# Source-degree counting moved wholly into the first layer's visits, inverse square root taken before the second layer, and a fourth PSUM bank for the count blocks

A Trainium2 kernel in raw Bass, reviewed for correctness before it was run.

## The reference

~~~python
import numpy as np
import jax
import jax.numpy as jnp
def _softmax(x, axis=-1):
    return jax.nn.softmax(x, axis=axis)
def _gelu(x):
    return jax.nn.gelu(x, approximate=True)
def _silu(x):
    return jax.nn.silu(x)
def _sigmoid(x):
    return jax.nn.sigmoid(x)
def _layernorm(x, axis=-1, eps=1e-05):
    m = jnp.mean(x, axis=axis, keepdims=True)
    v = jnp.var(x, axis=axis, keepdims=True)
    return (x - m) / jnp.sqrt(v + eps)
def _scatter_add(tgt, idx, src, axis=0):
    return tgt.at[idx].add(src)
def _segment_sum(src, seg, n):
    return jax.ops.segment_sum(src, seg, n)
kernel_name = 'mk_gnn_resnorm_d2_gnn_r8_44e15b'
def setup_inputs(seed: int=0):
    np.random.seed(seed)
    _w = jnp.asarray
    def _rec_inputs():
        import jax
        import jax.numpy as jnp
        _gk = jax.random.key(seed)
        x = -0.000202 + 1 * jax.random.normal(jax.random.fold_in(_gk, 1), (6250, 128), jnp.float32)
        src = jax.random.randint(jax.random.fold_in(_gk, 2), (100000,), 0, 6250, jnp.int32)
        dst = jnp.minimum((6250 * jax.random.uniform(jax.random.fold_in(_gk, 3), (100000,)) ** 2.0).astype(jnp.int32), 49999)
        _o = jnp.argsort(dst, stable=True)
        src = src[_o]
        dst = dst[_o]
        edge_type_8 = jax.random.randint(jax.random.fold_in(_gk, 12), (100000,), 0, 8, jnp.int32)
        return (x, src, dst, edge_type_8)
    x, src, dst, edge_type_8 = _rec_inputs()
    def _L0_gnn_setup():
        import jax, jax.numpy as jnp
        import numpy as np
        N, E = (6250, 100000)
        IN, HID, R, B, L = (128, 128, 8, 4, 3)
        EPS = 1e-05
        def _rgcn_conv(x, src, dst, etype, bases_l, comp_l, root_l, bias_l):
            weight = jnp.einsum('rb,bio->rio', comp_l, bases_l)
            h = jnp.einsum('ni,rio->nro', x, weight)
            msg = h[src, etype]
            seg = dst * R + etype
            cnt = jax.ops.segment_sum(jnp.ones((msg.shape[0],), dtype=x.dtype), seg, num_segments=N * R)
            norm = 1.0 / jnp.maximum(cnt[seg], 1.0)
            agg = jax.ops.segment_sum(msg * norm[:, None], dst, num_segments=N)
            return agg + x @ root_l + bias_l
        def _batch_norm(x, w, b):
            m = x.mean(axis=0)
            v = x.var(axis=0)
            return (x - m) * jax.lax.rsqrt(v + EPS) * w + b
        key = jax.random.key(seed)
        ks = jax.random.split(key, 8)
        x = jax.random.normal(ks[0], (N, IN), dtype=jnp.float32)
        edge_index = jax.random.randint(ks[1], (2, E), 0, N, dtype=jnp.int32)
        edge_type = jax.random.randint(ks[2], (E,), 0, R, dtype=jnp.int32)
        bases = jax.random.normal(ks[3], (L, B, IN, HID), dtype=jnp.float32) * 0.05
        comp = jax.random.normal(ks[4], (L, R, B), dtype=jnp.float32) * 0.3
        root = jax.random.normal(ks[5], (L, IN, HID), dtype=jnp.float32) * 0.05
        bias = jax.random.normal(ks[6], (L, HID), dtype=jnp.float32) * 0.01
        bn_weight = 1.0 + 0.1 * jax.random.normal(ks[7], (L - 1, HID), dtype=jnp.float32)
        bn_bias = jnp.zeros((L - 1, HID), dtype=jnp.float32)
        return dict(x=x, edge_index=edge_index, edge_type=edge_type, bases=bases, comp=comp, root=root, bias=bias, bn_weight=bn_weight, bn_bias=bn_bias)
    _L0_gnn_all = _L0_gnn_setup()
    _L0_gnn_in = {k: v for k, v in _L0_gnn_all.items() if k in ('bases', 'comp', 'root', 'bias', 'bn_weight', 'bn_bias')}
    del _L0_gnn_all
    def _L1_gnn_setup():
        import jax, jax.numpy as jnp
        import numpy as np
        NUM_LAYERS = 3
        key = jax.random.key(seed)
        k1, k2, k3, k4, k5, k6 = jax.random.split(key, 6)
        N, E, IN, H, OUT = (12500, 200000, 128, 64, 128)
        x = jax.random.normal(k1, (N, IN), dtype=jnp.float32)
        edge_index = jax.random.randint(k2, (2, E), 0, N, dtype=jnp.int64)
        W_in = jax.random.normal(k3, (IN, H), dtype=jnp.float32) / np.sqrt(IN)
        b_in = jax.random.normal(k4, (H,), dtype=jnp.float32) * 0.01
        W_out = jax.random.normal(k5, (H, OUT), dtype=jnp.float32) / np.sqrt(H)
        b_out = jax.random.normal(k6, (OUT,), dtype=jnp.float32) * 0.01
        return {'x': x, 'edge_index': edge_index, 'W_in': W_in, 'b_in': b_in, 'W_out': W_out, 'b_out': b_out}
    _L1_gnn_all = _L1_gnn_setup()
    _L1_gnn_in = {k: v for k, v in _L1_gnn_all.items() if k in ('W_in', 'b_in', 'W_out', 'b_out')}
    del _L1_gnn_all
    return {'x': x, 'src': src, 'dst': dst, 'edge_type_8': edge_type_8, 'L0_gnn_bases': _L0_gnn_in['bases'], 'L0_gnn_comp': _L0_gnn_in['comp'], 'L0_gnn_root': _L0_gnn_in['root'], 'L0_gnn_bias': _L0_gnn_in['bias'], 'L0_gnn_bn_weight': _L0_gnn_in['bn_weight'], 'L0_gnn_bn_bias': _L0_gnn_in['bn_bias'], 'L1_gnn_W_in': _L1_gnn_in['W_in'], 'L1_gnn_b_in': _L1_gnn_in['b_in'], 'L1_gnn_W_out': _L1_gnn_in['W_out'], 'L1_gnn_b_out': _L1_gnn_in['b_out']}
def reference(x, src, dst, edge_type_8, L0_gnn_bases, L0_gnn_comp, L0_gnn_root, L0_gnn_bias, L0_gnn_bn_weight, L0_gnn_bn_bias, L1_gnn_W_in, L1_gnn_b_in, L1_gnn_W_out, L1_gnn_b_out):
    import jax
    import jax.numpy as jnp
    def _L0_gnn_ref(x, edge_index, edge_type, bases, comp, root, bias, bn_weight, bn_bias):
        import jax, jax.numpy as jnp
        import numpy as np
        N, E = (6250, 100000)
        IN, HID, R, B, L = (128, 128, 8, 4, 3)
        EPS = 1e-05
        def _rgcn_conv(x, src, dst, etype, bases_l, comp_l, root_l, bias_l):
            weight = jnp.einsum('rb,bio->rio', comp_l, bases_l)
            h = jnp.einsum('ni,rio->nro', x, weight)
            msg = h[src, etype]
            seg = dst * R + etype
            cnt = jax.ops.segment_sum(jnp.ones((msg.shape[0],), dtype=x.dtype), seg, num_segments=N * R)
            norm = 1.0 / jnp.maximum(cnt[seg], 1.0)
            agg = jax.ops.segment_sum(msg * norm[:, None], dst, num_segments=N)
            return agg + x @ root_l + bias_l
        def _batch_norm(x, w, b):
            m = x.mean(axis=0)
            v = x.var(axis=0)
            return (x - m) * jax.lax.rsqrt(v + EPS) * w + b
        src, dst = (edge_index[0], edge_index[1])
        for l in range(L - 1):
            x = _rgcn_conv(x, src, dst, edge_type, bases[l], comp[l], root[l], bias[l])
            x = _batch_norm(x, bn_weight[l], bn_bias[l])
            x = jax.nn.relu(x)
        x = _rgcn_conv(x, src, dst, edge_type, bases[L - 1], comp[L - 1], root[L - 1], bias[L - 1])
        return x
    def _L1_gnn_ref(x, edge_index, W_in, b_in, W_out, b_out):
        import jax, jax.numpy as jnp
        import numpy as np
        NUM_LAYERS = 3
        N = x.shape[0]
        row, col = (edge_index[0], edge_index[1])
        h = x @ W_in + b_in
        deg = jax.ops.segment_sum(jnp.ones(row.shape[0], dtype=h.dtype), row, num_segments=N)
        deg_inv_sqrt = jnp.where(deg > 0, jax.lax.rsqrt(jnp.maximum(deg, 1.0)) * jnp.where(deg > 0, 1.0, 0.0), 0.0)
        edge_weight = deg_inv_sqrt[row] * deg_inv_sqrt[col]
        acc = h
        cur = h
        for _ in range(NUM_LAYERS):
            msgs = cur[col] * edge_weight[:, None]
            cur = jax.ops.segment_sum(msgs, row, num_segments=N)
            acc = acc + cur
        final = acc / (NUM_LAYERS + 1)
        return final @ W_out + b_out
    edge_index = jnp.stack([src, dst])
    x = _layernorm(x + _L0_gnn_ref(x, edge_index, edge_type_8, L0_gnn_bases, L0_gnn_comp, L0_gnn_root, L0_gnn_bias, L0_gnn_bn_weight, L0_gnn_bn_bias), axis=-1)
    x = _layernorm(x + _L1_gnn_ref(x, edge_index, L1_gnn_W_in, L1_gnn_b_in, L1_gnn_W_out, L1_gnn_b_out), axis=-1)
    return x
_drawn_inputs = setup_inputs
def setup_inputs(seed=0):
    import zlib
    import numpy as np
    out = dict(_drawn_inputs(seed))
    spreads = {'L0_gnn_bn_bias': (0.0, 0.1)}
    factors = {'L0_gnn_bias': 4.851, 'L1_gnn_b_in': 4.345, 'L1_gnn_b_out': 5.283}
    for name, (base, spread) in spreads.items():
        noise = np.random.default_rng([zlib.crc32(name.encode()), seed]).standard_normal(out[name].shape)
        drawn = base * np.exp(spread * noise) if base else spread * noise
        out[name] = jnp.asarray(drawn.astype(out[name].dtype))
    for name, factor in factors.items():
        out[name] = (out[name] * factor).astype(out[name].dtype)
    return out
~~~

## The kernel before

This version passed the check below.

Parts that the change does not touch are left out, as marked.

~~~python
from contextlib import ExitStack
import numpy as np
import concourse.bass as bass
from concourse import mybir
ALU = mybir.AluOpType
ACT = mybir.ActivationFunctionType
F32 = mybir.dt.float32
F16 = mybir.dt.float16
BF16 = mybir.dt.bfloat16
I32 = mybir.dt.int32
N, E, D, H = 6250, 100000, 128, 64
R, BASES, LAYERS, HOPS = 8, 4, 3, 3
EPS = 1e-5
BW = 512
NB = -(-N // BW)
NP = NB * BW
NBLK = -(-N // 128)
NROW = NBLK * 128
LAST = N - (NBLK - 1) * 128
EP, EC = 125, 800
assert EP * EC == E
CH = 4
HI = BW // 128
NODST = 1048576.0
NET = -(-E // 128)
NV = NET + NBLK - 1
VB = 7
NVP = CH * -(-NV // CH)
NQ = NVP // CH
NVW = -(-NQ // 2)
NETP = NVP - NBLK + 1
MV = 16
SV = 16
W2 = 256
BANKS = (0, 1, 2, 3)
DG = 8
LAG = 3
COLS = 64 * 128
SU = 16
SH = SU // 2
EMPTY = 2048
NSI = EC // SU
PAD = 8
SORT = 1024
LEVELS = SORT.bit_length() - 1
DUMMIES = NB * (PAD - 1)
CHUNKS = -(-(EC + DUMMIES) // PAD)
LIST_TILES = -(-(E + EP * DUMMIES) // 128)
LT = -(-LIST_TILES // 128)
LIST_ROWS = LT * 128 * 128 // PAD
DST_BITS, LOW_BITS = 13, 9
KEY = 1 << 30
GROUP_BITS, TYPE_BITS = 13, 3
NO_GROUP = 2.0 ** 65
BIG = 4096.0
PLAN = tuple(range(4, 4 + 9 * 10, 10))
NO_DST = (1 << DST_BITS) - 1
NO_KEY = 384.0
CELL_STEP = 64
NCELL = NB * NBLK
PERIOD = 16
NF = (LIST_TILES - 1) // PERIOD
CELLS_UP = 128 * -(-NCELL // 128)
CK = CELLS_UP // 128
NM = LIST_TILES + NCELL - 1
NMP = 4 * -(-NM // 4)
MT = -(-NM // 128)
MW = (512, 512, NMP - 1024)
ROUND = 16
NPK = -(-NM // ROUND)
SEG = NPK * ROUND
NSLOT = NCELL + NF + 4
TRASH = NCELL + NF
DR = 12
SR = 12
KR = 4
HB = 7
HG = NBLK // HB
RING = 4
XR = 4
PARTS = 3 * H
LASTW = 128
EXTRA_END = -(-NF // HG)
assert N - (NB - 1) * BW <= LASTW and NBLK == HB * HG and EXTRA_END + 2 < NB and NMP <= 1536
assert LAYERS * NQ // 6 >= EC // DG and NV % 2 == 0 and NVP <= 128 * VB
assert EC + DUMMIES <= SORT and N <= NO_DST and BW == 1 << LOW_BITS and NBLK < CELL_STEP
assert R == 1 << TYPE_BITS and N <= 1 << GROUP_BITS and EC % SU == 0 and NBLK <= 64
def build(nc, x, src, dst, etype, bases, comp, root, bias, bn_w, bn_b, w_in, b_in, w_out, b_out, out):
    with ExitStack() as ctx:
        def sb(name, shape, dt=F32):
            return ctx.enter_context(nc.sbuf_tensor(name, shape, dt))
        def sem(name):
            return ctx.enter_context(nc.semaphore(name))
        def dram(name, shape, dt=F32):
            return nc.dram_tensor(name, shape, dt).ap()
        msg_table = dram("msg_table", (NROW * R, D))
        edge_rows = dram("edge_rows", (E, 2))
        visit_rows = dram("visit_rows", (128 * NETP, 3))
        placed_dst = edge_rows[0:E, :]
        key_list = dram("key_list", (LIST_ROWS + EP * CHUNKS, PAD))
        counts_dram = dram("counts", (128, NSLOT * BW), F16)
        inv_sqrt_dram = dram("inv_sqrt", (NROW,))
        xT = sb("xT", [128, NP])
# ... lines 104 to 107 left out
        area = sb("area", [128, 7 * 1024])
        visit_src = sb("visit_src", [128, NVP], I32)
        visit_tile = sb("visit_tile", [128, VB], I32)
        visit_pack = sb("visit_pack", [1, NVW], I32)
        edge_area = sb("edge_area", [128, 6 * EC])
        unsorted = sb("unsorted", [1, 1], I32)
        next_dst = sb("next_dst", [EP, 2], I32)
        bases_sb = sb("bases_sb", [128, BASES, D])
        comp_sb = sb("comp_sb", [128, LAYERS * R * BASES])
        root_sb = sb("root_sb", [128, LAYERS, D])
        bias_sb = sb("bias_sb", [128, LAYERS])
        bn_sb = sb("bn_sb", [128, 2, LAYERS - 1])
        w_in_sb = sb("w_in_sb", [128, 2 * H])
        w_out_sb = sb("w_out_sb", [2 * H, D])
# ... lines 122 to 127 left out
        shares = sb("shares", [EP, 2, 2, R])
        iota_rows = sb("iota_rows", [128, VB])
        iota16 = sb("iota16", [128, BW], F16)
        ident = sb("ident", [128, 128])
# ... lines 132 to 135 left out
        earlier = sb("earlier", [128, 128])
        zeros16 = sb("zeros16", [128, BW], F16)
        eps = sb("eps", [128, 1])
        stage_addr = sb("stage_addr", [EP, SU], I32)
# ... lines 140 to 196 left out
        AT = 6 * EC
        DHOT = NBLK + 1 + 128
# ... lines 199 to 217 left out
        AT = 64 * CK
# ... lines 219 to 232 left out
        AT = DR * 64
# ... lines 234 to 251 left out
        psum = ctx.enter_context(nc.psum_tensor("psum", [128, 8, 512], F32))
# ... lines 253 to 307 left out
        NXT = -(-NBLK // 4)
        CONSTANTS = 17
        EMPTY_PER = (128 * NETP - E) // 32
        assert 32 * EMPTY_PER == 128 * NETP - E
        EMPTY_OUT = 32
        PARAMS = 8 + LAYERS + 2 * (LAYERS - 1)
        blocks_of = [range(4 * m, min(4 * m + 4, NBLK)) for m in range(NXT)]
        def blocks_built(k, c=0):
            return NM * (NQ * (k - 1) + c) // (2 * NQ)
        def built(k, c):
            return range(blocks_built(k, c), blocks_built(k, c + 1)) if k else range(0)
        def chunk_number(hop, w, g=0):
            return (NB * hop + w) * HG + g
        def extra_of(w, g):
            n = HG * (w - 1) + g
            return n if 0 <= n < NF else None
        def group_end(m):
            return min((m + 1) * HB * 128 - 1, NP - 1) // BW + 1
        def cols_of(w):
            return BW if w < NB - 1 else LASTW
        def visits(k, v=0):
            return NV * k + v
        def visit_loads(k, v):
            return 16 * (visits(k, v) // MV + 1)
        def pairs(k, q=0):
            return NV // 2 * k + q
        def degree_batch(k, c):
            n, rest = divmod(NQ * k + c, 6)
            return n if rest == 0 and n < EC // DG else None
        def chunk_of(c):
            return range(CH * c, min(CH * c + CH, NV))
        def pairs_of(c):
            return range(CH // 2 * c, min(CH // 2 * c + CH // 2, NV // 2))
        def pair_column(pack, q):
            by = 6 * (q % 4) - 7
            return ((pack << -by) if by < 0 else (pack >> by)) & (COLS - 128)
        def apart(engine):
            engine.sem_inc(passed, 1)
        block = ctx.enter_context(nc.Block())
        @block.sync
        def _(sp):
            sp.dma_start(bases_sb[:, :, :], bases[0].rearrange("b i o -> i b o")).then_inc(bases_in, 16)
            sp.dma_start(comp_sb[:, :], comp.rearrange("(a l) r b -> a (l r b)", a=1).to_broadcast([128, LAYERS * R * BASES])).then_inc(bases_in, 16)
            sp.dma_start(dst_i, dst.rearrange("(p c) -> p c", p=EP)).then_inc(edges_in, 16)
            sp.dma_start(type_i, etype.rearrange("(p c) -> p c", p=EP)).then_inc(edges_in, 16)
            sp.dma_start(next_dst[0:EP - 1, :], dst[EC:E].rearrange("(p c) -> p c", c=EC)[:, 0:2]).then_inc(edges_in, 16)
            sp.dma_start(src_i, src.rearrange("(p c) -> p c", p=EP)).then_inc(edges_in, 16)
# ... lines 355 to 361 left out
            sp.dma_start(root_sb[:, :, :], root.rearrange("l i o -> i l o")).then_inc(params_in, 16)
            for layer in range(LAYERS):
                sp.dma_start(bias_sb[:, layer:layer + 1], bias[layer].rearrange("(o a) -> o a", a=1)).then_inc(params_in, 16)
            for layer in range(LAYERS - 1):
                sp.dma_start(bn_sb[:, 0, layer:layer + 1], bn_w[layer].rearrange("(o a) -> o a", a=1)).then_inc(params_in, 16)
                sp.dma_start(bn_sb[:, 1, layer:layer + 1], bn_b[layer].rearrange("(o a) -> o a", a=1)).then_inc(params_in, 16)
# ... lines 368 to 381 left out
            def store_blocks(k):
                for m in range(blocks_built(k), blocks_built(k + 1)):
                    sp.wait_ge(block_kept, m + 1)
                    at = sp.value_load(store_at[0:1, m:m + 1], min_val=0, max_val=(NSLOT - 1) * BW)
                    sp.dma_start(counts_dram[:, bass.ds(at, BW)], kept[:, m % KR, :]).then_inc(block_stored[m % KR], 16)
            table(0)
            sp.wait_ge(keys_written, 16 * CHUNKS)
            sp.wait_ge(x_turned, NXT)
            sp.dma_start(list_rows, key_list[0:LIST_ROWS, :].rearrange("(j p n) w -> p j (n w)", j=LT, p=128)).then_inc(list_in, 16)
            for layer in range(1, LAYERS):
# ... lines 392 to 400 left out
                store_blocks(layer)
            sp.wait_ge(deg_done, 1)
            sp.dma_start(inv_sqrt_dram.rearrange("(b n) -> b n", b=NBLK), deg_out).then_inc(deg_out_s, 16)
            sp.wait_ge(scale_clear, 1)
            for r in range(KR):
                sp.wait_ge(block_stored[r], 16 * len(range(r, NM, KR)))
            sp.wait_ge(deg_out_s, 16)
            def load_scale():
# ... lines 409 to 440 left out
        def _(pool):
# ... lines 442 to 449 left out
            g.memset(ident16[:, :], 0.0).then_inc(constants, 1)
            g.memset(zeros16[:, :], 0.0).then_inc(constants, 1)
            g.memset(eps[:, :], EPS).then_inc(constants, 1)
            g.memset(mean_w[:, :], 1.0 / D).then_inc(constants, 1)
            g.iota(iota[:, :], [[1, BW]], base=0, channel_multiplier=0, allow_small_or_imprecise_dtypes=True).then_inc(constants, 1)
            g.iota(iota16[:, :], [[1, BW]], base=0, channel_multiplier=0, allow_small_or_imprecise_dtypes=True).then_inc(constants, 1)
            g.memset(carry16[:, :], 0.0).then_inc(constants, 1)
            g.iota(iota_rows[:, :], [[128, VB]], base=0, channel_multiplier=1, allow_small_or_imprecise_dtypes=True).then_inc(constants, 1)
            g.iota(iota_visit[:, :], [[1, NVP]], base=0, channel_multiplier=0, allow_small_or_imprecise_dtypes=True).then_inc(constants, 1)
            pool.wait_ge(constants, 12)
            for m in (ident, ident16, carry16[:, 128:256]):
# ... lines 461 to 469 left out
            def place_dst(n):
                def turn(i, peeled=False):
                    for h in range(2):
                        if not peeled:
                            pool.wait_ge(written_dst[h], 16 * SH * i + 16 * SH * NSI * n)
                        here = slice(h * SH, (h + 1) * SH)
                        g.tensor_copy(stage_addr[:, here], address[:, bass.ds(SU * i + h * SH, SH)]).then_inc(placing, 1)
                        g.tensor_copy(stage_pay[:, here, :], payload[:, bass.ds(SU * i + h * SH, SH), :]).then_inc(placing, 1)
                        pool.wait_ge(placing, 4 * i + 2 * h + 2 + 4 * NSI * n)
                        apart(pool)
                        for c in range(h * SH, (h + 1) * SH):
                            g.indirect_dma_start(out=placed_dst, out_offset=bass.IndirectOffsetOnAxis(ap=stage_addr[:, c:c + 1], axis=0),
                                                 in_=stage_pay[:, c, :], in_offset=None).then_inc(written_dst[h], 16)
                turn(0, peeled=True)
                with pool.Fori(1, NSI) as i:
                    turn(i)
            def visit(k):
                if k == 0:
                    pool.wait_ge(visits_ready, 1)
                for v in range(NV):
                    n = visits(k, v)
                    if n >= MV:
                        pool.wait_ge(visit_summed, n - MV + 1)
                    g.indirect_dma_start(out=msg[:, n % MV, :], out_offset=None, in_=msg_table,
                                         in_offset=bass.IndirectOffsetOnAxis(ap=visit_src[:, v:v + 1], axis=0)).then_inc(visit_in[n % MV], 16)
            def load_tiles():
                pool.wait_ge(tiles_planned, 1)
                for j in range(MT):
                    g.indirect_dma_start(out=tile_keys[:, 128 * j:128 * j + 128], out_offset=None,
                                         in_=key_list[0:LIST_ROWS, :].rearrange("(t n) w -> t (n w)", n=128 // PAD),
                                         in_offset=bass.IndirectOffsetOnAxis(ap=tile_of[:, j:j + 1], axis=0)).then_inc(rows_of_tiles_in, 16)
            pool.wait_ge(empty_out, EMPTY_OUT)
            pool.wait_ge(plan_ready, 1)
# ... lines 503 to 512 left out
            pool.wait_ge(rows_out, 16)
            for j in range(VB):
                g.indirect_dma_start(out=runs[:, j, :, :].rearrange("p e w -> p (e w)"), out_offset=None,
                                     in_=visit_rows.rearrange("(t e) w -> t (e w)", e=128),
                                     in_offset=bass.IndirectOffsetOnAxis(ap=visit_tile[:, j:j + 1], axis=0)).then_inc(tiles_in, 16)
            for k in range(LAYERS):
                for s in range(4):
                    pool.wait_ge(table_out[s], 16 * len(range(s, NBLK * (k + 1), 4)))
                visit(k)
                if k == 0:
                    load_tiles()
        @block.scalar
        def _(act):
            a = nc.scalar
            def build(k):
                first, last = blocks_built(k), blocks_built(k + 1)
                for m in range(first, last):
                    act.wait_ge(block_carried, m + 1)
                    if m >= KR:
                        act.wait_ge(block_stored[m % KR], 16 * (m // KR))
                    a.copy(kept[:, m % KR, :], psum[:, 4 + m % 3, :]).then_inc(block_kept, 1)
            def table(layer):
                for nb in range(NBLK):
                    n = NBLK * layer + nb
                    act.wait_ge(table_mm, n + 1)
                    if n >= 4:
                        act.wait_ge(table_out[n % 4], 16 * (n // 4))
                    if layer == 0:
                        a.copy(table_stage[:, n % 4, 512:1024], psum[:, 2 * (n % 3) + 1, :])
                    a.copy(table_stage[:, n % 4, 0:512], psum[:, 2 * (n % 3), :]).then_inc(table_act, 1)
            def root_part(layer):
                for c in range(NB):
                    act.wait_ge(root_mm, NB * layer + c + 1)
                    a.activation(agg[:, chunk[c]], psum[:, c % 6, :], ACT.Identity, bias=bias_sb[:, layer:layer + 1]).then_inc(root_kept, 1)
            act.wait_ge(params_in, 16 * PARAMS)
            act.wait_ge(constants, CONSTANTS)
            for m in range(NXT):
                act.wait_ge(x_turned, m + 1)
                w = len(blocks_of[m]) * 128 if m < NXT - 1 else LAST
                a.copy(xT[:, m * BW:m * BW + w], psum[:, m % 4, 0:w]).then_inc(x_kept, 1)
            act.wait_ge(empty_out, EMPTY_OUT)
            table(0)
            root_part(0)
            act.wait_ge(rows_ready, 1)
            act.dma_start(visit_rows[0:E, :].rearrange("(p c) w -> p (c w)", p=EP), edge_words[:, :, :].rearrange("p c w -> p (c w)")).then_inc(rows_out, 16)
            for layer in range(LAYERS):
                if layer == LAYERS - 1:
                    act.wait_ge(deg_ready, 1)
                    a.activation(deg_r, deg_r, ACT.Sqrt).then_inc(root_ready, 1)
                    break
                act.wait_ge(var_ready, layer + 1)
                a.activation(affine[:, 0:1], moments[:, 1:2], ACT.Sqrt, bias=eps[:, 0:1]).then_inc(std_ready, 1)
                act.wait_ge(affine_ready, layer + 1)
                for c in range(NB):
                    a.activation(cur[:, live[c]], agg[:, live[c]], ACT.Relu, bias=affine[:, 3:4], scale=affine[:, 2:3]).then_inc(act_layer, 1)
                table(layer + 1)
                root_part(layer + 1)
                if layer == 0:
                    act.wait_ge(build_ready, 1)
                build(layer + 1)
            def deviations(n, c):
                act.wait_ge(ln_var, NB * n + c + 1)
                bl = blocks_of[c]
                here = slice(bl[0], bl[-1] + 1)
                a.activation(deviation[:, here], node_moments[:, here, 1], ACT.Sqrt, bias=eps[:, 0:1]).then_inc(ln_std, 1)
            act.wait_ge(deg_out_s, 16)
            for c in range(NB + 3):
                if c < NB:
                    deviations(0, c)
                if 2 <= c < NB + 2:
                    act.wait_ge(ln_back, c - 1)
                    at, w = (c - 2) * BW, len(blocks_of[c - 2]) * 128
                    a.copy(xT[:, at:at + w], psum[:, 4 + c % 2, 0:w]).then_inc(ln_out, 1)
                if c >= 3:
                    at = c - 3
                    act.wait_ge(proj_mm, at + 1)
                    a.activation(cur[0:H, chunk[at]], psum[0:H, 6 + at % 2, :], ACT.Identity, bias=b_in_sb[0:H, 0:1]).then_inc(proj_kept, 1)
                    a.activation(bufD[H:2 * H, chunk[at]], psum[H:2 * H, 6 + at % 2, :], ACT.Identity, bias=b_in_sb[H:2 * H, 0:1]).then_inc(first_kept, 1)
            for hop in range(HOPS):
                for m in range(HG):
                    n = HG * hop + m
                    here = slice(m * HB, m * HB + HB)
                    act.wait_ge(hop_turned, n + 1)
                    if hop and m == 0:
                        act.wait_ge(counts_used, chunk_number(hop, 0))
                    a.copy(parts[:, here, 0:H], psum[:, 4 + m % 4, 0:HB * H].rearrange("p (b n) -> p b n", n=H)).then_inc(hop_kept, 1)
                    act.wait_ge(rest_ready, n + 1)
                    a.copy(parts[:, here, H:2 * H], rest.rearrange("p (b n) -> p b n", n=H)).then_inc(hop_low, 1)
            for c in range(NB):
                act.wait_ge(out_mm, c + 1)
                a.activation(cur[:, chunk[c]], psum[:, c % 8, :], ACT.Identity, bias=b_out_sb[:, 0:1], scale=1.0 / (HOPS + 1)).then_inc(out_biased, 1)
            for c in range(NB):
                deviations(1, c)
        @block.tensor
        def _(pe):
# ... lines 608 to 610 left out
            for m in range(NXT):
                if m >= 4:
                    pe.wait_ge(x_kept, m - 3)
                for j, nb in enumerate(blocks_of[m]):
                    p = 128 if nb < NBLK - 1 else LAST
                    last = t.transpose(psum[:, m % 4, j * 128:j * 128 + p], rows[0:p, nb, :], ident[0:p, 0:p])
                last.then_inc(x_turned, 1)
# ... lines 618 to 648 left out
            def turn_tiles():
                pe.wait_ge(tiles_in, 16 * VB)
                for w in range(3):
                    for j in range(VB):
# ... lines 653 to 723 left out
                                        weights[:, half * 4:half * 4 + 4, :].rearrange("p r d -> p (r d)"), start=True, stop=True)
                    last.then_inc(table_mm, 1)
            def root_product(layer, source):
                pe.wait_ge(table_act, NBLK * (layer + 1))
                if layer:
                    pe.wait_ge(table_dve, NBLK * layer)
                for c in range(NB):
                    if c >= 6:
                        pe.wait_ge(root_kept, NB * layer + c - 5)
                    t.matmul(psum[:, c % 6, :], root_sb[:, layer, :], source[:, chunk[c]], start=True, stop=True).then_inc(root_mm, 1)
            def degree(block, low, **flags):
                return t.matmul(psum[0:NBLK, 7, 0:128], block, low, skip_group_check=True, **flags)
            def visit(k):
                pe.wait_ge(root_kept, NB * (k + 1))
                banks = BANKS
                carry = [None]
                def count_block(m):
                    pe.wait_ge(src_hot_ready, m + 1)
                    if m >= 3:
                        pe.wait_ge(block_kept, m - 2)
                    t.matmul(psum[:, 4 + m % 3, :], dst_hot[:, m % DR, :], src_hot[:, m % SR, :],
                             start=True, stop=False).then_inc(block_summed, 1)
                    if m % ROUND == 0 or carry[0] is None:
                        carry[0] = pe.value_load(carry_pack[0:1, m // ROUND:m // ROUND + 1], min_val=0, max_val=2 ** ROUND - 1)
                    if m == 0:
                        last = t.matmul(psum[:, 4, :], carry16[:, 0:128], zeros16[:, :], start=False, stop=True)
                    else:
                        by = 7 - m % ROUND
                        column = ((carry[0] << by) if by >= 0 else (carry[0] >> -by)) & 128
                        pe.wait_ge(block_kept, m)
                        last = t.matmul(psum[:, 4 + m % 3, :], carry16[:, bass.ds(column, 128)], kept[:, (m - 1) % KR, :], start=False, stop=True)
                    last.then_inc(block_carried, 1)
                def sums(c):
                    blocks = list(built(k, c))
                    if c >= len(banks):
                        pe.wait_ge(visit_added, pairs(k, pairs_of(c - len(banks))[-1] + 1))
                    for v in chunk_of(c):
                        n = visits(k, v)
                        at = v % CH // 2 * W2
                        pe.wait_ge(visit_ready, n + 1)
                        pe.wait_ge(visit_in[n % MV], visit_loads(k, v))
                        t.matmul(psum[:, banks[c % len(banks)], at:at + W2], msg[:, n % MV, :], visit_sel[:, n % SV, :],
                                 start=v % 2 == 0, stop=v % 2 == 1).then_inc(visit_summed, 1)
                        if blocks:
                            count_block(blocks.pop(0))
                    for m in blocks:
                        count_block(m)
                    batch = degree_batch(k, c)
                    if batch is not None:
                        pe.wait_ge(degree_ready, batch + 1)
                        for j in range(DG):
                            u = degree_hot[:, batch % 2, j, :]
                            last = degree(u[:, 0:NBLK], u[:, NBLK + 1:NBLK + 129], start=False, stop=False)
                        last.then_inc(degrees, 1)
                for c in range(NQ):
                    sums(c)
                    if k == 0:
# ... lines 781 to 789 left out
            def hop_sums(hop):
                flat = parts.rearrange("p b n -> p (b n)")
                for w in range(NB):
                    at, cols = NB * hop + w, cols_of(w)
                    if w == EXTRA_END + 2 and hop < HOPS - 1:
                        for m in range(4):
                            turn_group(hop + 1, m)
                    if at >= 2:
                        pe.wait_ge(sums_folded, at - 1)
                    for g in range(HG):
# ... lines 800 to 808 left out
                        last.then_inc(counts_used, 1)
                        if w == 0 and g + 4 < HG:
                            turn_group(hop, g + 4)
                        e = extra_of(w, g)
                        if e is not None:
                            x = NF * hop + e
                            pe.wait_ge(extra_read[x % XR], 16 * (x // XR + 1))
                            if x >= 2:
                                pe.wait_ge(extras_folded, x - 1)
                            column = pe.value_load(extra_at[0:1, 0, e:e + 1], min_val=0, max_val=(NBLK - 1) * PARTS)
                            bank = 4 + 2 * (x % 2)
                            t.matmul(psum[:, bank, :], flat[:, bass.ds(column, 2 * H)], extra_in[:, x % XR, :], start=True, stop=True)
                            t.matmul(psum[:, bank + 1, :], flat[:, bass.ds(column + H, 2 * H)], extra_in[:, x % XR, :],
                                     start=True, stop=True).then_inc(extras_used, 1)
            def turn_rows(n, c):
# ... lines 824 to 838 left out
                if c >= 2:
                    pe.wait_ge(first_kept, c - 1)
                t.matmul(psum[:, 6 + c % 2, :], w_in_sb[:, :], xT[:, chunk[c]], start=True, stop=True).then_inc(proj_mm, 1)
            pe.wait_ge(x_kept, NXT)
            pe.wait_ge(weights_ready, 1)
            table_blocks(0, xT, 0, NBLK // 3)
            dst_before()
            table_blocks(0, xT, NBLK // 3, NBLK)
            root_product(0, xT)
            sum_ranks()
            src_before()
            spread_blocks()
            spread_ends()
            pe.wait_ge(root_kept, NB)
            turn_tiles()
            pe.wait_ge(visits_ready, 1)
            degree(zeros16[0:EP, 0:NBLK], zeros16[0:EP, 0:128], start=True, stop=False)
            for layer in range(LAYERS):
                visit(layer)
                if layer < LAYERS - 1:
                    pe.wait_ge(weights_ready, layer + 2)
                    table_blocks(layer + 1, cur, 0, NBLK)
                    root_product(layer + 1, cur)
                    if layer == 0:
                        turn_rows_of_tiles()
                        pe.wait_ge(build_ready, 1)
            degree(zeros16[0:EP, 0:NBLK], zeros16[0:EP, 0:128], start=False, stop=True).then_inc(degrees, 1)
            pe.wait_ge(visit_added, pairs(LAYERS))
            for c in range(NB + 3):
                if c < NB:
                    turn_rows(0, c)
                if 2 <= c < NB + 2:
                    turn_back(c - 2)
                if c >= 3:
                    project(c - 3)
            pe.wait_ge(first_kept, NB)
            for m in range(4):
                turn_group(0, m)
            for hop in range(HOPS):
                hop_sums(hop)
            for c in range(NB):
                pe.wait_ge(hop_scaled, NB * HOPS + c + 1)
                if c >= 8:
                    pe.wait_ge(out_biased, c - 7)
                t.matmul(psum[:, c % 8, :], w_out_sb[:, :], bufD[:, chunk[c]], start=True, stop=True).then_inc(out_mm, 1)
# ... lines 884 to 887 left out
        def _(dve):
# ... lines 889 to 894 left out
            def make_weights(layer):
# ... lines 896 to 898 left out
                for b in range(BASES):
                    for r in range(R):
                        at = (layer * R + r) * BASES + b
                        factor = comp_sb[:, at:at + 1]
                        if b == 0:
                            last = v.tensor_scalar(weights[:, r, :], bases_sb[:, b, :], factor, None, ALU.mult)
                        else:
                            last = v.scalar_tensor_tensor(out=weights[:, r, :], in0=bases_sb[:, b, :], scalar=factor,
                                                          in1=weights[:, r, :], op0=ALU.mult, op1=ALU.add)
                        if b == BASES - 1 and r == R - 1:
                            last.then_inc(weights_ready, 1)
                        elif r == R - 1 or b == BASES - 1:
# ... lines 911 to 981 left out
            def plan_dst():
                dve.wait_ge(base_ready, 1)
                v.tensor_scalar(unsorted[:, :], psum[0:1, 7, NBLK:NBLK + 1], 0.0, None, ALU.is_gt).then_inc(plan_ready, 1)
                nb = NBLK - 1
                link(v.tensor_copy(cuts_i[:, 0, 0:nb], psum[:, 7, 0:nb]))
                link(v.tensor_copy(cuts_i[0:nb, 1, 0:1], psum[0:nb, 7, 64:65]))
            def plan_visits():
# ... lines 989 to 993 left out
                link(v.scalar_tensor_tensor(out=column, in0=column_i, scalar=1.0, in1=iota_rows[0:nb, 0:1], op0=ALU.add, op1=ALU.add))
                v.tensor_scalar(reached, iota_visit[0:nb, :], column, None, ALU.is_ge).then_inc(blocks_ready, 1)
                link(v.scalar_tensor_tensor(out=row, in0=row_i, scalar=1.0, in1=iota[:, 0:nb], op0=ALU.add, op1=ALU.add))
                passed_blocks, tile_f = visit_row[:, 0, :], visit_row[:, 1, :]
# ... lines 998 to 1135 left out
            def find_norms():
# ... lines 1137 to 1140 left out
                for j in range(2):
                    for k in range(R):
                        link(v.scalar_tensor_tensor(out=run_place, in0=in_end[:, j, k, :], scalar=missing[:, j, k:k + 1], in1=run_place, op0=ALU.mult, op1=ALU.add))
                v.reciprocal(edge_words[:, :, 2], run_place).then_inc(rows_ready, 1)
            def split_sources():
                link(v.tensor_scalar(group_i, low_i, 7, None, ALU.logical_shift_right))
# ... lines 1147 to 1332 left out
            def visit(k):
# ... lines 1334 to 1345 left out
                def spread_sources(c):
                    for m in built(k, c):
                        if m >= SR:
                            dve.wait_ge(block_summed, m - SR + 1)
                        v.tensor_scalar(dst_hot[:, m % DR, :], iota16[:, 0:128], dst_rel[:, m:m + 1], None, ALU.is_equal)
                        v.tensor_scalar(src_hot[:, m % SR, :], iota16[:, :], src_rel[:, m:m + 1], None, ALU.is_equal).then_inc(src_hot_ready, 1)
                def count_degrees(c):
                    batch = degree_batch(k, c)
                    if batch is None:
                        return
                    if batch >= 2:
                        dve.wait_ge(degrees, batch - 1)
                    u, here = degree_hot[:, batch % 2, :, :], slice(DG * batch, DG * batch + DG)
                    for to, high, n in ((u[:, :, 0:NBLK], src_block, NBLK), (u[:, :, NBLK + 1:NBLK + 129], src_low, 128)):
# ... lines 1360 to 1421 left out
            def normalise(n, other):
# ... lines 1423 to 1435 left out
                def scale_rows(c):
                    dve.wait_ge(ln_std, base + c + 1)
                    bl = blocks_of[c]
                    here = deviation[:, bl[0]:bl[-1] + 1]
                    link(v.reciprocal(here, here))
                    if n == 0 and c >= 4:
                        dve.wait_ge(ln_back, c - 3)
                    for j, nb in enumerate(bl):
                        to = sel[:, c % 4, j * 128:(j + 1) * 128] if n == 0 else cur[:, nb * 128:(nb + 1) * 128]
                        last = v.tensor_scalar(to, psum[:, c % 4, j * 128:(j + 1) * 128], node_moments[:, nb, 0:1],
                                               deviation[:, nb:nb + 1], ALU.subtract, ALU.mult)
# ... lines 1447 to 1454 left out
            for layer in range(LAYERS):
                if layer and layer + 1 < LAYERS:
                    make_weights(layer + 1)
                visit(layer)
                if layer == 0:
                    v.memset(bufE[0:H, NROW:NP], 0.0).then_inc(scale_clear, 1)
                if layer == LAYERS - 1:
                    break
                for c in range(NB):
                    last = v.bn_stats(stats[:, c, :], agg[:, live[c]])
                link(last)
                v.bn_aggr(moments[:, :], stats[:, :, :].rearrange("p c s -> p (c s)")).then_inc(var_ready, 1)
                dve.wait_ge(std_ready, layer + 1)
                link(v.reciprocal(affine[:, 1:2], affine[:, 0:1]))
                link(v.tensor_tensor(affine[:, 2:3], affine[:, 1:2], bn_sb[:, 0, layer:layer + 1], ALU.mult))
                link(v.tensor_tensor(affine[:, 0:1], moments[:, 0:1], affine[:, 2:3], ALU.mult))
                v.tensor_tensor(affine[:, 3:4], bn_sb[:, 1, layer:layer + 1], affine[:, 0:1], ALU.subtract).then_inc(affine_ready, 1)
                table(layer + 1)
                if layer == 0:
                    keep_rows_of_tiles()
            dve.wait_ge(degrees, EC // DG + 1)
            link(v.tensor_copy(deg_f, psum[0:NBLK, 7, 0:128]))
            v.tensor_scalar(deg_r, deg_f, 1.0, None, ALU.max).then_inc(deg_ready, 1)
            dve.wait_ge(root_ready, 1)
            link(v.reciprocal(deg_r, deg_r))
            v.scalar_tensor_tensor(out=deg_out, in0=deg_f, scalar=0.0, in1=deg_r, op0=ALU.is_gt, op1=ALU.mult).then_inc(deg_done, 1)
            normalise(0, agg)
            dve.wait_ge(scale_in, 16)
            scale, sums, scaled, edge_sums = bufE[0:H, :], bufD[0:H, :], cur[0:H, :], agg[0:H, :]
            link(v.memset(edge_sums, 0.0))
            link(v.memset(sums, 0.0))
            for c in range(NB):
                dve.wait_ge(proj_kept, c + 1)
                v.tensor_tensor(scaled[:, chunk[c]], scaled[:, chunk[c]], scale[:, chunk[c]], ALU.mult).then_inc(hop_scaled, 1)
            of_hop = (edge_sums, sums, edge_sums)
            for m in range(HG):
                split_group(0, m)
            dve.wait_ge(hop_scaled, NB)
            link(v.tensor_tensor(scale, scale, scale, ALU.mult))
            for hop in range(HOPS):
                to = of_hop[hop]
                for w in range(NB):
                    fold_extras(hop, w, to)
                    if w == NB - 1 and hop < HOPS - 1:
                        split_group(hop + 1, 0)
                    fold_sums(hop, w, to)
                    if w >= EXTRA_END and hop < HOPS - 1:
                        scale_next(hop, w, to)
                if hop == HOPS - 1:
# ... lines 1504 to 1515 left out
_INS = ["x", "src", "dst", "edge_type_8", "L0_gnn_bases", "L0_gnn_comp", "L0_gnn_root", "L0_gnn_bias", "L0_gnn_bn_weight",
        "L0_gnn_bn_bias", "L1_gnn_W_in", "L1_gnn_b_in", "L1_gnn_W_out", "L1_gnn_b_out"]
def kernel(**inputs):
    import concourse.bacc as bacc
    from concourse.bass_utils import run_bass_kernel_spmd
    nc = bacc.Bacc("TRN2", target_bir_lowering=False, num_devices=1)
    arrays, args = {}, []
    for name in _INS:
        a = np.ascontiguousarray(inputs[name])
        arrays[f"in_{name}"] = a
        args.append(nc.dram_tensor(f"in_{name}", a.shape, mybir.dt.from_np(a.dtype), kind="ExternalInput").ap())
    args.append(nc.dram_tensor("out", (N, D), F32, kind="ExternalOutput").ap())
    build(nc, *args)
    return run_bass_kernel_spmd(nc, [arrays], core_ids=[0]).results[0]["out"]
~~~

## The change

The out-degree counts needed by the second GNN used to be accumulated in PSUM bank 7 across all three RGCN layers. They are now accumulated in chunks 100 to 199 of layer 0, after the planning steps. The degrees are copied out and their inverse square roots computed after DVE's `table(1)` and before its `visit(1)`, which takes that chain off the end of layer 2. Bank 7 then joins banks 4 to 6 as a fourth rotating bank for the count blocks of layers 1 and 2.

~~~diff
--- before.py
+++ after.py
@@ -52,8 +52,9 @@
 KEY = 1 << 30
 GROUP_BITS, TYPE_BITS = 13, 3
 NO_GROUP = 2.0 ** 65
 BIG = 4096.0
+DEGREES = 100
 PLAN = tuple(range(4, 4 + 9 * 10, 10))
 NO_DST = (1 << DST_BITS) - 1
 NO_KEY = 384.0
 CELL_STEP = 64
@@ -81,9 +82,9 @@
 PARTS = 3 * H
 LASTW = 128
 EXTRA_END = -(-NF // HG)
 assert N - (NB - 1) * BW <= LASTW and NBLK == HB * HG and EXTRA_END + 2 < NB and NMP <= 1536
-assert LAYERS * NQ // 6 >= EC // DG and NV % 2 == 0 and NVP <= 128 * VB
+assert NQ >= DEGREES + EC // DG and NV % 2 == 0 and NVP <= 128 * VB
 assert EC + DUMMIES <= SORT and N <= NO_DST and BW == 1 << LOW_BITS and NBLK < CELL_STEP
 assert R == 1 << TYPE_BITS and N <= 1 << GROUP_BITS and EC % SU == 0 and NBLK <= 64
 def build(nc, x, src, dst, etype, bases, comp, root, bias, bn_w, bn_b, w_in, b_in, w_out, b_out, out):
     with ExitStack() as ctx:
@@ -331,10 +332,10 @@
             return 16 * (visits(k, v) // MV + 1)
         def pairs(k, q=0):
             return NV // 2 * k + q
         def degree_batch(k, c):
-            n, rest = divmod(NQ * k + c, 6)
-            return n if rest == 0 and n < EC // DG else None
+            n = c - DEGREES
+            return n if k == 0 and 0 <= n < EC // DG else None
         def chunk_of(c):
             return range(CH * c, min(CH * c + CH, NV))
         def pairs_of(c):
             return range(CH // 2 * c, min(CH // 2 * c + CH // 2, NV // 2))
@@ -529,9 +530,9 @@
                 for m in range(first, last):
                     act.wait_ge(block_carried, m + 1)
                     if m >= KR:
                         act.wait_ge(block_stored[m % KR], 16 * (m // KR))
-                    a.copy(kept[:, m % KR, :], psum[:, 4 + m % 3, :]).then_inc(block_kept, 1)
+                    a.copy(kept[:, m % KR, :], psum[:, 4 + m % 4, :]).then_inc(block_kept, 1)
             def table(layer):
                 for nb in range(NBLK):
                     n = NBLK * layer + nb
                     act.wait_ge(table_mm, n + 1)
@@ -556,10 +557,8 @@
             act.wait_ge(rows_ready, 1)
             act.dma_start(visit_rows[0:E, :].rearrange("(p c) w -> p (c w)", p=EP), edge_words[:, :, :].rearrange("p c w -> p (c w)")).then_inc(rows_out, 16)
             for layer in range(LAYERS):
                 if layer == LAYERS - 1:
-                    act.wait_ge(deg_ready, 1)
-                    a.activation(deg_r, deg_r, ACT.Sqrt).then_inc(root_ready, 1)
                     break
                 act.wait_ge(var_ready, layer + 1)
                 a.activation(affine[:, 0:1], moments[:, 1:2], ACT.Sqrt, bias=eps[:, 0:1]).then_inc(std_ready, 1)
                 act.wait_ge(affine_ready, layer + 1)
@@ -567,8 +566,10 @@
                     a.activation(cur[:, live[c]], agg[:, live[c]], ACT.Relu, bias=affine[:, 3:4], scale=affine[:, 2:3]).then_inc(act_layer, 1)
                 table(layer + 1)
                 root_part(layer + 1)
                 if layer == 0:
+                    act.wait_ge(deg_ready, 1)
+                    a.activation(deg_r, deg_r, ACT.Sqrt).then_inc(root_ready, 1)
                     act.wait_ge(build_ready, 1)
                 build(layer + 1)
             def deviations(n, c):
                 act.wait_ge(ln_var, NB * n + c + 1)
@@ -738,11 +739,11 @@
                 banks = BANKS
                 carry = [None]
                 def count_block(m):
                     pe.wait_ge(src_hot_ready, m + 1)
-                    if m >= 3:
-                        pe.wait_ge(block_kept, m - 2)
-                    t.matmul(psum[:, 4 + m % 3, :], dst_hot[:, m % DR, :], src_hot[:, m % SR, :],
+                    if m >= 4:
+                        pe.wait_ge(block_kept, m - 3)
+                    t.matmul(psum[:, 4 + m % 4, :], dst_hot[:, m % DR, :], src_hot[:, m % SR, :],
                              start=True, stop=False).then_inc(block_summed, 1)
                     if m % ROUND == 0 or carry[0] is None:
                         carry[0] = pe.value_load(carry_pack[0:1, m // ROUND:m // ROUND + 1], min_val=0, max_val=2 ** ROUND - 1)
                     if m == 0:
@@ -750,9 +751,9 @@
                     else:
                         by = 7 - m % ROUND
                         column = ((carry[0] << by) if by >= 0 else (carry[0] >> -by)) & 128
                         pe.wait_ge(block_kept, m)
-                        last = t.matmul(psum[:, 4 + m % 3, :], carry16[:, bass.ds(column, 128)], kept[:, (m - 1) % KR, :], start=False, stop=True)
+                        last = t.matmul(psum[:, 4 + m % 4, :], carry16[:, bass.ds(column, 128)], kept[:, (m - 1) % KR, :], start=False, stop=True)
                     last.then_inc(block_carried, 1)
                 def sums(c):
                     blocks = list(built(k, c))
                     if c >= len(banks):
@@ -853,17 +854,20 @@
             turn_tiles()
             pe.wait_ge(visits_ready, 1)
             degree(zeros16[0:EP, 0:NBLK], zeros16[0:EP, 0:128], start=True, stop=False)
             for layer in range(LAYERS):
+                if layer == 1:
+                    pe.wait_ge(deg_ready, 1)
                 visit(layer)
+                if layer == 0:
+                    degree(zeros16[0:EP, 0:NBLK], zeros16[0:EP, 0:128], start=False, stop=True).then_inc(degrees, 1)
                 if layer < LAYERS - 1:
                     pe.wait_ge(weights_ready, layer + 2)
                     table_blocks(layer + 1, cur, 0, NBLK)
                     root_product(layer + 1, cur)
                     if layer == 0:
                         turn_rows_of_tiles()
                         pe.wait_ge(build_ready, 1)
-            degree(zeros16[0:EP, 0:NBLK], zeros16[0:EP, 0:128], start=False, stop=True).then_inc(degrees, 1)
             pe.wait_ge(visit_added, pairs(LAYERS))
             for c in range(NB + 3):
                 if c < NB:
                     turn_rows(0, c)
@@ -1470,15 +1474,15 @@
                 link(v.tensor_tensor(affine[:, 0:1], moments[:, 0:1], affine[:, 2:3], ALU.mult))
                 v.tensor_tensor(affine[:, 3:4], bn_sb[:, 1, layer:layer + 1], affine[:, 0:1], ALU.subtract).then_inc(affine_ready, 1)
                 table(layer + 1)
                 if layer == 0:
+                    dve.wait_ge(degrees, EC // DG + 1)
+                    link(v.tensor_copy(deg_f, psum[0:NBLK, 7, 0:128]))
+                    v.tensor_scalar(deg_r, deg_f, 1.0, None, ALU.max).then_inc(deg_ready, 1)
                     keep_rows_of_tiles()
-            dve.wait_ge(degrees, EC // DG + 1)
-            link(v.tensor_copy(deg_f, psum[0:NBLK, 7, 0:128]))
-            v.tensor_scalar(deg_r, deg_f, 1.0, None, ALU.max).then_inc(deg_ready, 1)
-            dve.wait_ge(root_ready, 1)
-            link(v.reciprocal(deg_r, deg_r))
-            v.scalar_tensor_tensor(out=deg_out, in0=deg_f, scalar=0.0, in1=deg_r, op0=ALU.is_gt, op1=ALU.mult).then_inc(deg_done, 1)
+                    dve.wait_ge(root_ready, 1)
+                    link(v.reciprocal(deg_r, deg_r))
+                    v.scalar_tensor_tensor(out=deg_out, in0=deg_f, scalar=0.0, in1=deg_r, op0=ALU.is_gt, op1=ALU.mult).then_inc(deg_done, 1)
             normalise(0, agg)
             dve.wait_ge(scale_in, 16)
             scale, sums, scaled, edge_sums = bufE[0:H, :], bufD[0:H, :], cur[0:H, :], agg[0:H, :]
             link(v.memset(edge_sums, 0.0))
~~~

## The check

The check is the build for the chip, then a run in the instruction-level simulator with its race detector on. The run must end, and the outputs must be finite and agree with the reference within bounds. The ways it can end:

A. it passes
B. a data race: two accesses to the same memory (SBUF, PSUM or DRAM) that nothing orders, a PSUM bank conflict among them
C. a semaphore race: a wait that different increments can meet, or an increment or clear that is not ordered with a wait and can change what the wait sees
D. deadlock or hang: instructions wait on each other for ever, whether the build finds the cycle, the simulator stops, or the run times out
E. NaN or inf turns up in an output or on the way
F. wrong values: finite, but they differ from the reference by more than the check allows
G. a read of memory that was never written or still holds another tile's data, or an access out of bounds
H. the build refuses the kernel: no space, an operand or instruction that the hardware rules do not allow, or a check of the builder such as low-precision accumulation
I. the chip stops the program with an error

## The review, before the run

**Constants.** NV = 782 + 49 - 1 = 830, NVP = 832, NQ = 208. EC // DG = 100 batches fall on c = 100..199 with k == 0, so the new assert holds (208 >= 200). PLAN ends at 84. The `degrees` count reaches 100 from the batches plus 1 from the closing matmul, and DVE waits for `EC // DG + 1` = 101.

**Degree buffers.** Batches now come every chunk. DVE writes `degree_hot[:, batch % 2]` after `dve.wait_ge(degrees, batch - 1)`, so batch-2 has been consumed. For that, PE must finish chunk c-2. PE then needs `visit_added` for chunk c-6, and with LAG = 3 DVE has passed that chunk. No cycle found. The old version already used these buffers in layer 0.

**Bank 7.**
- The group opens before the loop and closes after `visit(0)`.
- DVE's copy to `deg_f` follows the 101 wait.
- PE's first count block in bank 7 is m = 3 of layer 1, behind `pe.wait_ge(deg_ready, 1)`, which follows the linked copy.
- Table and root products use banks 0..5.
- The tile turns previously ran while this group was open, so they cannot have used its region.

**Count-block rotation.** Block m waits `block_kept` >= m-3, so the copy of m-4 is done. ACT and both PE matmuls use m % 4, and m == 0 hard-codes bank 4, which agrees.

At the layer boundaries only the last block is not awaited by PE itself:
- Layer 1 ends at m = 752. It was in bank 6 and is now in bank 4, which `table_blocks(2)` rewrites. That product reads `cur`, which ACT writes after `build(1)`, so the `act_layer` dependency should order it.
- Layer 2 ends at m = 1506, now in bank 6, which `project(0)` rewrites. It reads `xT` from ACT's `ln_out` copies, which follow `build(2)` on the same engine.
- The old code already relied on ACT's order: in `table(0)` only the second copy increments.

**Deadlock around layer 1.** DVE's order is table(1), 101 wait, `deg_ready`, `keep_rows_of_tiles`, `root_ready` wait. ACT finishes `root_part(1)`, waits `deg_ready`, gives `root_ready`, then waits `build_ready`. PE issues the tile turns before waiting on `build_ready` and `deg_ready`. Each wait is met by work already issued.

**Orderings lost at the end of layer 2.**
- DVE now enters `normalise(0, agg)` without the old degree waits. Layer 1 already goes from `visit(1)` straight to `bn_stats` on `agg`, so the end of `visit` evidently settles `agg`.
- PE still waits `visit_added, pairs(LAYERS)`. The row turns follow the last count matmuls in PE order.
- `load_scale` no longer learns of layer 2's end through `deg_done`. It still waits for every `block_stored`, which implies PE carried block 1506, after the last visit matmul.

**Least trust: storage of `deg_f`, `deg_r` and `deg_out`.** Their definitions are unchanged and not shown. They are now written at the start of layer 1, and `deg_out` must survive until SP stores it after `store_blocks(2)`. The `act.wait_ge(deg_out_s, 16)` before the layer norm suggests that `deg_out` shares bytes with something ACT writes there, such as `deviation` or `cur[0:H]`.

If the storage is `cur`, DVE's writes of `deg_f` and `deg_r` race PE's `root_product(1, cur)`. If it is the hot or selection buffers, layers 1 and 2 overwrite it: a race where no wait orders the overwrite after DVE's last degree instruction, and otherwise wrong degrees. If the storage is its own, or was shared only with degree data dead after layer 0, all is well. No visible line settles this. The edit handles bank 7 and the ACT and DVE reordering consistently, which makes overlooked storage less likely.

**Numerics.** The counts and formula are the same, and small integers sum exactly in fp32.

A 0.64, B 0.17, C 0.01, D 0.04, E 0.02, F 0.09, G 0.02, H 0.01, I 0.00

Forecast: A.

## The result

The version passed the check. It also gave the right result on a Trainium2 chip.

## Which parts matter

Each of these was run through the same check:

- the change without its part at lines 533 to 561 (from `a.copy(kept[:, m % KR, :], psum[:, 4 + m % 3, :]).then_inc(block_kept,`) of the kernel before: failed with a data race ("PsumBankConflict: PSUM bank conflict (core 0): Activation READ(psum) and the earlier PE WRITE(psum) both use PSUM bank 4, partitions 0-31, and nothing orders them: the earlier instruction is PE instruction #2046 and engine Activation is only synchronized with PE instructions through #2044. Two engines may not access one 2048-byte PSUM bank within the same 32-partition quadrant at the same time, reads included and whether or not their bytes overlap (here partitions 0-127 on PE and 0-127 on Activation): the bank is one single-ported RAM per partition and t")
- the change without its part at lines 754 to 858 (from `last = t.matmul(psum[:, 4 + m % 3, :], carry16[:, bass.ds(column, 128)`) of the kernel before: deadlocked ("DeadlockException: Deadlock detected! / simulate(): machine quiescent with 18 timeline(s) still parked — deadlock: /   core 0 I-25123: parked on SemWait { wait: SyncWait { sync_type: semaphore, id: 212, ant_name: Some("visit_summed"), wait_mode: sem_ge_imm, wait_value: Some(831), wait_reg: None }, receive_overhead_ns: 8 }")
- the change without its part at lines 865 to 1480 (from `degree(zeros16[0:EP, 0:NBLK], zeros16[0:EP, 0:128], start=False, stop=`) of the kernel before: deadlocked ("DeadlockException: Deadlock detected! / simulate(): machine quiescent with 10 timeline(s) still parked — deadlock: /   core 0 I-25123: parked on SemWait { wait: SyncWait { sync_type: semaphore, id: 212, ant_name: Some("visit_summed"), wait_mode: sem_ge_imm, wait_value: Some(831), wait_reg: None }, receive_overhead_ns: 8 }")

## Why

**Count-block banks.** PE's two matmuls and ACT's copy now all use `4 + m % 4`, and `m == 0` writes bank 4, which agrees.

When PE starts block m, the carry matmul of block m-1 has already waited `pe.wait_ge(block_kept, m)` with that block's number. Copies 0 to m-2 are therefore done, and only copy m-1 can be in flight, in another bank. This is stronger than the new `pe.wait_ge(block_kept, m - 3)`, so the reuse distance is safe with room to spare.

The slip that breaks it is a formula that differs between engines, and the run that kept ACT's old copy shows it (it also kept ACT's old square root, which comes after all the copies). The formulas first differ at m = 3: PE fills bank 7 while ACT would read bank 4. Block 4's first matmul writes bank 4, and PE knows only that copies 0 to 2 are done. The report names bank 4, a PE write and an ACT read that nothing orders, which fits. Its instruction numbers are not tied to a trip here.

**The degree total.** Batches 0 to 99 fall on chunks 100 to 199 of layer 0 (NQ = 208). The closing matmul after `visit(0)` makes 101, which DVE awaits with `dve.wait_ge(degrees, EC // DG + 1)`.

In PE's order the closing matmul comes before `table_blocks(1)`. In DVE's order the wait comes after `table(1)`, so the increment does not depend on anything DVE issues after its wait.

The run without lines 754 to 858 drops this matmul, PE's `deg_ready` wait and the carry matmul's `m % 4`, while the old closing matmul stays deleted. `degrees` then stops at 100, DVE never gives `deg_ready`, and ACT waits for it. The printed waiter wants `visit_summed` 831. Layer 0 gives 830, so it wants the first sum of layer 1, which PE never reached. That run says nothing of the second matmul's `m % 4`, because no count block ran.

**DVE's place in the order.** PE waits for `deg_ready` before `visit(1)`, and ACT waits for it before `build(1)`. DVE gives it after `table(1)` and before its own `visit(1)`.

The run without lines 865 to 1480 leaves DVE's chain after the layer loop and keeps the old closing matmul, which PE does not reach. PE stands at `deg_ready` before layer 1, while DVE must pass `visit(1)`, which needs PE's sums, before it can give it. The same wait for 831 is printed.

**Bank 7 between the degrees and block 3.** DVE copies `psum[0:NBLK, 7, 0:128]` after 101. PE's first count block there is m = 3 of layer 1, behind `deg_ready`.

A second chain exists. `count_block` waits for `src_hot_ready`, which DVE gives in `visit(1)`, after its `root_ready` wait. ACT gives `root_ready` only after `deg_ready`. The explicit PE wait may thus be redundant, but no run removed it alone.

**Ends of layers.** NM = 1507, so layer 1 builds blocks 0 to 752 and layer 2 builds 753 to 1506. The last copies read banks 4 and 6. ACT issues each `build` before the activations that feed PE's next users of those banks. The full version passed the race detector there.

**Not settled.** The storage of `deg_f`, `deg_r` and `deg_out` is not visible. The correct result shows that nothing harmful overlaps them, not where they lie. No run left out the change to `degree_batch` alone, so batches spread over later layers with this early readout are not run. The three deadlock and conflict explanations join a left-out part to one printed waiter or access; the other parked engines are inferred from code order.

## On a chip

The version also gave the right result on a Trainium2 chip, so little is left open. The Trainium skill's page "PSUM — Partial Sum Buffer" says the hardware neither arbitrates nor stalls on a bank conflict but raises an error and may return wrong data. The bank orderings must therefore hold under every timing, and a single good run does not vary the timing; that last step rests on reasoning, with no measurement shown.

## The review in hindsight

The forecast was right. The deciding steps were the count to 101 and the check that "ACT and both PE matmuls use m % 4". Placing the `deg_ready`, `root_ready` and `build_ready` waits of the three engines in code order mattered as much. The left-out runs fail in the first two places and in DVE's position among those waits.

Two steps were weaker than the code allows. "Block m waits `block_kept` >= m-3, so the copy of m-4 is done" is true. The carry matmul's `pe.wait_ge(block_kept, m)` already orders copies up to m-1 before block m+1 starts, so the fourth bank adds no reuse risk. For bank 7 the review rested on `deg_ready` alone and did not name the second chain through `root_ready` and `src_hot_ready`.

The 0.17 on a race fits the storage whose definition is left out. It was named as open and not argued away, which was fair.

## What to carry to other kernels

When a PSUM rotation changes length, check that every engine's index formula changes with it. One reader left on the old modulus produced an unordered bank access here.
When a readout moves earlier, move its final increment and its consumer together, then place each engine's waits in code order. Dropping the closing matmul, or leaving the consumer after the loop, each deadlocked here.
For every reuse, also look for a stronger wait already on the path, to learn which wait carries the ordering.
